# A change to a kernel

A Trainium2 kernel in raw Bass. Each change is traced through the code before it is run; then its result is given, and at the end why.

## The inputs

From the reference program:

~~~python
kernel_name = 'mk_hybrid_d1_jaxref_r8_972ff3'
~~~

The reference program's inputs, by name, type and shape:

~~~text
L0_attn_a_query: float32 [4, 512, 128]
L0_attn_a_W_qkv: float32 [384, 128]
L0_attn_a_b_qkv: float32 [384]
L0_attn_a_W_out: float32 [128, 128]
L0_attn_a_b_out: float32 [128]
L0_attn_a_weight_q: float32 [16, 3, 8]
L0_attn_a_weight_v: float32 [16, 3, 8]
L0_attn_b_Wq: float32 [128, 128]
L0_attn_b_bq: float32 [128]
L0_attn_b_Wk: float32 [128, 128]
L0_attn_b_bk: float32 [128]
L0_attn_b_Wv: float32 [128, 128]
L0_attn_b_bv: float32 [128]
L0_attn_b_Wo: float32 [128, 128]
L0_attn_b_bo: float32 [128]
L0_attn_b_Ws: float32 [16, 128]
L0_attn_b_bs: float32 [16]
L0_ffn_Wg: float32 [128, 8]
L0_ffn_W1: float32 [8, 128, 256]
L0_ffn_W2: float32 [8, 256, 128]
~~~

## The kernel

This version passes the check below. Parts that the changes do not touch are left out, as marked.

~~~python
from contextlib import ExitStack
import concourse.bass as bass
from concourse import mybir
F32 = mybir.dt.float32
F16 = mybir.dt.float16
BF16 = mybir.dt.bfloat16
ALU = mybir.AluOpType
ACT = mybir.ActivationFunctionType
AX_X = mybir.AxisListType.X
P = 128
B, L, D = 4, 512, 128
T = L // P
H, DH = 16, 8
GROUPS, HG = 4, 4
# ... lines 15 to 35 left out
BANDS = [(0, 16, 0), (16, 32, 1), (32, 64, 2), (64, 128, None)]
# ... lines 37 to 39 left out
UNITS = HG * T + HG + HG // 2
# ... lines 41 to 43 left out
PT_RING = 8
SCORE_RING = 3
PART = DH + 1
NG = B * GROUPS
# ... lines 48 to 50 left out
    def link(self, ins):
        self.n += 1
        ins.then_inc(self.sem, 1)
        self.eng.wait_ge(self.sem, self.n)
def qk_at(g):
    return 0 if g else 4
def key_range(t):
    return max(t - 1, 0), min(t + 1, T - 1) + 1
# ... lines 59 to 77 left out
def row_unit(u):
    return min(u // HG, T + 1), u - HG * min(u // HG, T + 1)
def row_of(unit):
    g, u = divmod(unit, UNITS)
    return g * ROWS + min(u // HG, T + 1)
NORM_AT, KV_AT, AGAIN_AT = 9, 13, 20
KV_ONE = 2
PAIR = 2
ROWS_SEL = PAIR * SLOT
MORE_ROUNDS = {(g, u) for g in range(1, 5) for u in range(0, UNITS, 2)} | {(5, u) for u in (0, 2, 4)}
A_PERIOD = 3
LANE_BEFORE = {2: 0, 3: 2}
GATE_SPREAD = ((0, 1, 2, 3, 4, 5),)
IN_RING, Y_RING = 8, 4
# ... lines 92 to 94 left out
class Wave:
    def __init__(self, tag, first, count):
        self.tag, self.first, self.count = tag, first, count
        self.jt = count * T
# ... lines 99 to 101 left out
    def holds(self, b):
        return self.first <= b < self.first + self.count
# ... lines 104 to 106 left out
LATE = Wave("late", 0, 3)
PAIRS = EARLY.first * E
NT_EARLY, NT = EARLY.nt, LATE.nt
WAVE = LATE.count
# ... lines 111 to 119 left out
C_AT = {(0, 11): ("turn", 2), (0, 16): ("turn", 3), (0, 18): ("score",),
        (1, 6): ("qkv", 2, 0), (1, 17): ("qkv", 2, 1), (2, 6): ("qkv", 2, 2), (2, 17): ("qkv", 2, 3),
        (3, 6): ("qkv", 3, 0), (3, 17): ("qkv", 3, 1), (4, 6): ("qkv", 3, 2), (6, 7): ("qkv", 3, 3)}
NORMS_C = {(0, 4): 2, (0, 7): 3}
BIAS_C = {3: 2, 7: 3}
# ... lines 125 to 129 left out
         (8, 16): (1, 0), (9, 16): (1, 1), (10, 16): (1, 2), (11, 16): (1, 3),
         (12, 16): (2, 0), (12, 18): (2, 1), (13, 7): (2, 2), (13, 16): (2, 3)}
NORMS = {(6, 6): 0, (10, 6): 1, (13, 5): 2}
EXPS = {(7, 18): 0, (11, 18): 1, (13, 18): 2}
GATES = {(7, 19): (0, 0), (7, 21): (0, 1), (8, 1): (0, 2), (8, 3): (0, 3), (8, 5): (0, 4), (8, 6): (0, 5),
         (11, 19): (1, 0), (11, 21): (1, 1), (12, 1): (1, 2), (12, 3): (1, 3), (12, 5): (1, 4), (12, 6): (1, 5),
         (13, 19): (2, 0), (13, 21): (2, 1), (14, 1): (2, 2), (14, 3): (2, 3), (14, 5): (2, 4), (14, 6): (2, 5)}
# ... lines 137 to 144 stand in the diff
    for a in range(2, B):
        step = n + 1 - A_PERIOD * (a - 2)
        if (a, step) != (2, 0) and 0 <= step < 7:
            yield step, a
def shared_bank_uses():
    order = [("qk", 0), ("qk", 1), ("kv", 0), ("again", 0)]
    for g in range(NG):
        at = {NORM_AT: ("norm", g - 1)} if g else {KV_ONE: ("kv", 1)}
        if g + 2 < NG:
            at[qk_at(g)], at[KV_AT] = ("qk", g + 2), ("kv", g + 2)
        if g + 1 < NG:
            at[AGAIN_AT] = ("again", g + 1)
        if g == SEL_GROUP:
            at[SEL_AT] = ("sel",)
        for u in range(UNITS):
            if (g, u) in TAILS:
                at[u] = ("tail", *TAILS[g, u])
            if (g, u) in ROUTES:
                at[u] = ("route", ROUTES[g, u])
            if (g, u) in C_AT:
                at[u] = C_AT[g, u]
        order += [at[u] for u in sorted(at)]
    order += [("norm", NG - 1)] + [("tail", B - 1, k) for k in range(4)]
# ... lines 168 to 171 left out
def tiles_ahead(k):
    first = sum(TILES_AHEAD[:k])
    return range(first, first + TILES_AHEAD[k])
def tiles_beside(m, half):
    first = sum(TILES_AHEAD) + sum(TILES_BESIDE[:m])
    middle, last = first + (TILES_BESIDE[m] + 1) // 2, first + TILES_BESIDE[m]
# ... lines 178 to 180 left out
def slot_count(w, slot):
    return len(range(slot, w.nt, Y_RING))
def build(nc, x, w_qv, w_out, haar, haar_inv, chan, rows, w_gate, w1, w2, w_qkv, w_s, w_o,
          ident, band_q, band_k, tri, iota, tie, kshift, out):
    ctx = ExitStack()
    with ctx:
        def sb(name, shape, dt=F32):
            return ctx.enter_context(nc.sbuf_tensor(name, shape, dt))
# ... lines 189 to 197 left out
        ROW = sb("ROW", [P, 5 * D])
# ... lines 199 to 224 left out
        XNT_ALL = sb("XNT_ALL", [P, B * L])
        COMB = sb("COMB", [P, B * T, E])
        QKV = sb("QKV", [P, B * T, 3 * D])
        VG = sb("VG", [P, B, D])
# ... lines 229 to 234 left out
        HXT = sb("HXT", [P, L])
        QS = sb("QS", [P, L])
        VS = sb("VS", [P, L])
        PR = sb("PR", [P, L])
        CS = sb("CS", [P, L])
# ... lines 240 to 259 left out
        GOT = [sb(f"GOT{n}", [P, HG, KV_W]) for n in range(2)]
        GOT_K = [sb(f"GOT_K{n}", [P, HG, K_W]) for n in range(2)]
        VGZ = [sb(f"VGZ{n}", [P, H, SLOT]) for n in range(2)]
        ROOM = [sb(f"ROOM{n}", [P, 2 * L]) for n in range(2)]
        QT1 = [sb(f"QT1{n}", [P, L], F16) for n in range(2)]
        QT2 = [sb(f"QT2{n}", [P, L], F16) for n in range(2)]
        KALL = [sb(f"KALL{n}", [P, KW], F16) for n in range(2)]
        KZ_LATER = [[sb(f"KZ{n}{i}", [P, L]) for i in range(HG)] for n in "BC"]
        KZ = [[r[:, :].bitcast(F16) for r in (QS, VS, PR, HXT)],
# ... lines 269 to 275 stand in the diff
        RD = sb("RD", [P, T * HG, 3])
        NRM = sb("NRM", [P, T * HG, 3, DH])
        AT = sb("AT", [P, T, D])
        ATT = CS
        CHAIN = [(HXT, QS, PR, CS), (KZ_LATER[0][0], KZ_LATER[0][1], KZ_LATER[0][2], KZ_LATER[0][3])]
        U32 = mybir.dt.uint32
        MSK = sb("MSK", [P, LATE.jt, E], BF16)
# ... lines 283 to 293 left out
        QKV_A, QKV_B = (QKV[:, lo:hi, :].rearrange("p n c -> p (n c)") for lo, hi in ((0, LATE.jt), (LATE.jt, B * T)))
# ... lines 295 to 299 left out
        XT_IN = {"late": [QKV_B[:, n * ROW_W:(n + 1) * ROW_W] for n in range(IN_RING)]}
        TH = {"late": [ROOM[0][:, n * HID:(n + 1) * HID] for n in range(2)]}
        WST = {"late": [*KZ_LATER[0], *KZ_LATER[1]]}
        YB = {"late": [[r.rearrange("p (t d) -> p t d", t=T) for r in pair]
                       for pair in ((QS[:, :], VS[:, :]), (PR[:, :], HXT[:, :]), (ROOM[1][:, 0:L], ROOM[1][:, L:2 * L]))]}
        early = QKV[:, EARLY.first * T:B * T, :].rearrange("p n c -> p (n c)")
        YB["early"] = [[early[:, n * L:(n + 1) * L].rearrange("p (t d) -> p t d", t=T) for n in (2 * b, 2 * b + 1)]
                       for b in range(EARLY.count)]
# ... lines 308 to 316 left out
        KV_ROWS = [nc.dram_tensor(f"kv_rows{b}", [L * H, KV_W], F32) for b in range(B)]
# ... lines 318 to 328 left out
        D_BANK = {"early": BANK[3:5], "late": BANK[3:4]}
        IDLE_BANK = BANK[2]
        CHAIN_BANK = [BANK[4:7], (BANK[2], BANK[3], BANK[7])]
        MISC16 = MISC[:, :].bitcast(F16)
        names = """x0_in haar_in first_in x1_in x_in rest_in bias_ready consts_ready
            a_mv a_rstd a_xn a_haar a_haar_s a_qv a_q_s a_prod a_coef a_coef_s a_back a_xb a_x1
            g_mv g_rstd g_xn g_t g_t_s g_logit g_sub g_exp g_comb
# ... lines 336 to 342 stand in the diff
        F = [{n: sem(f"ffn{f}_{n}") for n in ("up", "relu", "square", "square_act", "down", "acc")}
             for f in range(2)]
        R = {w.tag: {n: sem(f"{w.tag}_{n}") for n in
                     """twice mask idx table zeroed scattered tile_id tile_t tile_xt tile_up tile_relu tile_sq tile_down tile_y
                     tile_in0 tile_in1 tile_in2 tile_in3 tile_in4 tile_in5 tile_in6 tile_in7
                     y_out0 y_out1 y_out2 y_out3""".split() + [f"y_in{b}" for b in range(w.count)]}
             for w in (EARLY, LATE)}
        TILE_IN = {w.tag: [R[w.tag][f"tile_in{n}"] for n in range(IN_RING)] for w in (EARLY, LATE)}
        Y_OUT = {w.tag: [R[w.tag][f"y_out{n}"] for n in range(Y_RING)] for w in (EARLY, LATE)}
        Y_IN = {w.tag: [R[w.tag][f"y_in{b}"] for b in range(w.count)] for w in (EARLY, LATE)}
        KEYS_IN = [S["keys_in0"], S["keys_in1"]]
        TOP_KEYS_IN = [S["top_keys_in0"], S["top_keys_in1"]]
        GOT_IN = [S["got0"], S["got1"]]
# ... lines 356 to 358 left out
        def top_spread_done(g):
            return 16 * HG * (g // 2 + 1)
        def got_done(g):
            return 16 * HG * (g // 2 + 1)
        def full(*use):
            return USES[use] + 1
        def free(*use):
            return USES[use]
        def seq(b):
            return slice(b * T, (b + 1) * T)
        def cols(b, t=None):
            return slice(b * L, (b + 1) * L) if t is None else slice(b * L + t * P, b * L + (t + 1) * P)
# ... lines 371 to 399 left out
        def _(sp):
            sp.dma_start(X[:, seq(0), :], x[:, seq(0), :]).then_inc(S["x0_in"], 16)
            sp.dma_start(X[:, seq(1), :], x[:, seq(1), :]).then_inc(S["x1_in"], 16)
# ... lines 403 to 409 left out
            for b in range(2, B):
                sp.dma_start(X[:, seq(b), :], x[:, seq(b), :]).then_inc(S["x_in"], 16)
# ... lines 412 to 423 left out
            def spread(g):
                for i in range(HG):
                    r, a = slice(32 * i, 32 * i + 32), i % 2
                    last = L if a else KS0
                    sp.dma_start(KZ[g % 3][i][r, 0:last], KALL[g % 2][r, 0:last]).then_inc(KEYS_IN[g % 2], 16)
# ... lines 429 to 431 left out
            def spread_top(g):
                for i in range(HG):
                    r = slice(32 * i, 32 * i + 32)
                    sp.dma_start(KZ[g % 3][i][r, TOP_KEYS], KALL[g % 2][r, KS0:KW]).then_inc(TOP_KEYS_IN[g % 2], 16)
            def store_rows(b):
                sp.wait_ge(S["kv_ready"], b + 1)
                rows_b = KV_ROWS[b][:, :].rearrange("(t p h) c -> p t (h c)", t=T, p=P)
                sp.dma_start(rows_b, KV[:, :, :, :].rearrange("p t h c -> p t (h c)")).then_inc(S["kv_stored"], 16)
            def tile_numbers(w, n):
                _, read = nc.values_load_multi_w_load_instructions(
# ... lines 442 to 444 left out
            def tile_load(w, n, row):
                slot = n % IN_RING
# ... lines 447 to 450 left out
                sp.dma_start(XT_IN[w.tag][slot], XS[w.tag][:, :].rearrange("(r p) c -> p r c", p=P)[:, bass.DynSlice(row, 1), :]
                             .rearrange("p r c -> p (r c)")).then_inc(TILE_IN[w.tag][slot], 16)
                sp.dma_start(WST[w.tag][slot][:, :], W12[:, bass.DynSlice(row // w.jt, 1), :].rearrange("p e c -> p (e c)")
                             ).then_inc(TILE_IN[w.tag][slot], 16)
            def results(w):
                for slot in range(Y_RING):
                    sp.wait_ge(Y_OUT[w.tag][slot], 16 * slot_count(w, slot))
# ... lines 458 to 473 left out
            sp.wait_ge(S["misc_free"], free("qk", 0) + 1)
# ... lines 475 to 477 left out
            sp.wait_ge(S["misc_free"], free("qk", 1) + 1)
            spread(1)
            for g in range(NG):
                if g % GROUPS == GROUPS - 1 and g // GROUPS + 1 < B:
                    store_rows(g // GROUPS + 1)
                if g >= 2:
                    sp.wait_ge(S["misc_free"], free("qk", g) + 1)
                    spread(g)
                sp.wait_ge(S["misc_free"], free("kv", g) + 1)
# ... lines 487 to 491 left out
            sp.wait_ge(S["p2_done"], (NG - 2) * UNITS)
            for n in range(NT):
                if n % READ == 0:
                    read = tile_numbers(LATE, n)
                if n == HG:
                    sp.wait_ge(S["p2_done"], (NG - 1) * UNITS)
                tile_load(LATE, n, read[n % READ])
            def store(b):
                sp.dma_start(out[:, seq(b), :], X[:, seq(b), :]).then_inc(S["stored"], 16)
            sp.wait_ge(S["p2_done"], NG * UNITS)
            results(LATE)
            for b in range(WAVE):
                sp.wait_ge(S["x_sum"], EARLY.count + b + 1)
# ... lines 505 to 509 left out
        def _(pool):
            steps = Steps(pool, S["pool_step"])
            link = steps.link
            def rstd(n, b):
                m = stat_set(n, b)
                pool.wait_ge(S[n + "_mv"], b + 1)
                link(nc.gpsimd.tensor_scalar(VE[m][:, :], MV[m][:, :, 1], LN_EPS, None, ALU.add))
# ... lines 517 to 524 left out
            def with_bias(b, row):
                bias = ROW[:, row * D:(row + 1) * D].unsqueeze(1).to_broadcast([P, T, D])
                return nc.gpsimd.tensor_tensor(XB[b % 2][:, :, :], X[:, seq(b), :], bias, ALU.add)
            def stacks(b):
                qst, kst = QST[b % 2], KST[b % 2]
                q, k = heads(QKV[:, seq(b), 0:D]), heads(QKV[:, seq(b), D:2 * D])
                if b >= 2:
                    pool.wait_ge(S["misc_full"], full("again", (b - 1) * GROUPS - 1))
                    nc.gpsimd.memset(qst[:, :, :, SHIFT:SHIFT + 3], 0.0)
                pool.wait_ge(S["stack_hi"], b + 1)
                nc.gpsimd.tensor_tensor(qst[:, :, :, 2 * DH:3 * DH], q, qst[:, :, :, 0:DH], ALU.subtract)
                nc.gpsimd.tensor_tensor(kst[:, :, :, DH:2 * DH], k, kst[:, :, :, 0:DH], ALU.subtract).then_inc(S["stack"], 1)
            def key_rows(b):
                pool.wait_ge(S["stack"], b + 1)
# ... lines 539 to 550 stand in the diff
                odd = VG[64:128, b, :].rearrange("p (m two d) -> p m two d", two=2, d=DH)[:, :, 1, :]
                pair = vgz[:, :, :].rearrange("p (m two) c -> p m two c", two=2)
# ... lines 553 to 564 stand in the diff
                        bounds_check=L * H - 1, oob_is_err=False).then_inc(GOT_IN[g % 2], 16)
            def gathered(g):
                pool.wait_ge(GOT_IN[g % 2], got_done(g))
                if g >= 3:
                    pool.wait_ge(S["pv_done"], (g - 3) * ROWS + T + 1)
                if g >= 2:
                    pool.wait_ge(S["misc_full"], full("kv", g - 2))
                nc.gpsimd.tensor_copy(VSEL[g % 3][:, :, PART:PART + DH], GOT[g % 2][:, :, K_W:K_W + DH])
                nc.gpsimd.tensor_copy(GOT_K[g % 2][:, :, :], GOT[g % 2][:, :, 0:K_W]).then_inc(S["got_k"], 1)
            def attended(g):
                pool.wait_ge(S["misc_free"], free("norm", g) + 1)
                link(nc.gpsimd.tensor_tensor(SUM2[:, :, :], NRM[:, :, 0, :], NRM[:, :, 1, :], ALU.add))
                c = g % GROUPS * HG * DH
                o = AT[:, :, c:c + HG * DH].rearrange("p t (i d) -> p t i d", i=HG)
                two = SUM2[:, :, :].rearrange("p (t i) d -> p t i d", t=T)
                third = NRM[:, :, 2, :].rearrange("p (t i) d -> p t i d", t=T)
                nc.gpsimd.tensor_tensor(o, two, third, ALU.add).then_inc(S["att_done"], 1)
            def scatter(w, b, n):
                j, k = w.row_tiles(b).start + n // 2, n % 2
                if n == 0:
                    pool.wait_ge(R[w.tag]["zeroed"], 16)
                    pool.wait_ge(R[w.tag]["idx"], b - w.first + 1)
                    pool.wait_ge(R[w.tag]["twice"], b - w.first + 1)
# ... lines 588 to 593 stand in the diff
                if w is EARLY:
                    pool.wait_ge(R[w.tag]["tile_id"], n + 1)
                i = n if w is EARLY else slot
                nc.gpsimd.indirect_dma_start(
                    YT[w.tag][:, :], bass.IndirectOffsetOnAxis(ap=IDY[w.tag][:, i:i + 1], axis=0), YST[w.tag][slot], None,
                    bounds_check=2 * w.jt * P - 1, oob_is_err=False).then_inc(Y_OUT[w.tag][slot], 16)
            nc.gpsimd.memset(ZERO[:, :], 0.0).then_inc(S["zero_ready"], 1)
# ... lines 601 to 607 left out
            for b in range(2):
                with_bias(b, 0).then_inc(S["a_xb"], 1)
# ... lines 610 to 620 left out
            for b in range(2, B):
                pool.wait_ge(S["a_x1"], b - 1)
                with_bias(b, 0).then_inc(S["a_xb"], 1)
# ... lines 624 to 635 left out
            for b in range(2, B):
                for n in range(2 * T):
                    scatter(EARLY, b, n)
                    if (b, n) == (2, T - 1):
                        rstd("c", 0)
            stacks(0)
            rstd("c", 1)
            for n in range(NT_EARLY):
                tile_out(EARLY, n)
                if n == ROWS_TILE:
                    key_rows(0)
            for slot in range(Y_RING):
                pool.wait_ge(Y_OUT["early"][slot], 16 * slot_count(EARLY, slot))
# ... lines 649 to 687 stand in the diff
                if n == tiles_ahead(1)[-1]:
                    rstd("t", B - 1)
        @block.scalar
        def _(act):
            def a_step(s, a):
                hxt, qs, _, cs = CHAIN[a == 1]
                bank = CHAIN_BANK[a == 1]
                if s == 0:
                    act.wait_ge(S["a_haar"], a + 1)
                    nc.scalar.copy(hxt[:, :], bank[0][:, :]).then_inc(S["a_haar_s"], 1)
                elif s == 1:
                    act.wait_ge(S["a_qv"], 2 * a + 1)
                    src = bank[1][:, :].rearrange("p (t c) -> p t c", t=T)
                    dst = qs[:, :].rearrange("p (t c) -> p t c", t=T)
                    for lo, hi, w in BANDS:
                        if w is None:
                            nc.scalar.copy(dst[:, :, lo:hi], src[:, :, lo:hi]).then_inc(S["a_q_s"], 1)
                        else:
                            nc.scalar.activation(dst[:, :, lo:hi], src[:, :, lo:hi], ACT.Identity, scale=WPROD[:, w:w + 1],
                                                 bias=BQV[:, 0:1] if w == 0 else 0.0)
                elif s == 2:
                    act.wait_ge(S["a_coef"], a + 1)
                    nc.scalar.copy(cs[:, :], bank[0][:, :]).then_inc(S["a_coef_s"], 1)
# ... lines 711 to 719 left out
            def c_turned(c):
                if c >= EARLY.first:
                    act.wait_ge(S["misc_full"], full("turn", c))
                    nc.scalar.copy(XNT_ALL[:, cols(c)], MISC[:, :]).then_inc(S["misc_free"], 1)
# ... lines 724 to 726 left out
            def scores_out(w):
                if w:
                    act.wait_ge(S["misc_full"], full("score"))
# ... lines 730 to 732 left out
                nc.scalar.activation(SC[0:ROWS_SEL, 0:LH], MISC[0:ROWS_SEL, 0:LH], ACT.Identity,
                                     bias=BS[0:ROWS_SEL, 0:1]).then_inc(S["misc_free" if w else "sel_score_s"], 1)
            def tail(b, k):
                if k == 0:
                    act.wait_ge(S["misc_full"], full("tail", b, 0))
                    nc.scalar.activation(ATT[:, :], MISC[:, :], ACT.Copy, scale=1.0 / 3.0).then_inc(S["misc_free"], 1)
                elif k == 2:
                    act.wait_ge(S["misc_full"], full("tail", b, 2))
                    nc.scalar.copy(XNT_ALL[:, cols(b)], MISC[:, :]).then_inc(S["misc_free"], 1)
# ... lines 742 to 744 left out
            def t_exp(b):
                act.wait_ge(S["misc_free"], free("tail", b, 3) + 1)
# ... lines 747 to 767 left out
            def queries_qk(g):
                act.wait_ge(S["misc_full"], full("qk", g))
# ... lines 770 to 774 left out
            def global_keys_qk(g):
                nc.scalar.activation(KALL[g % 2][:, KG0:KS0], MISC16[:, L:L + N_GLOBAL], ACT.Identity,
                                     bias=KSH[:, GLOBAL:GLOBAL + 1]).then_inc(S["misc_free"], 1)
# ... lines 778 to 789 left out
            def tile_y(w, n):
                slot = n % Y_RING
                act.wait_ge(R[w.tag]["tile_down"], n + 1)
                if n >= Y_RING:
                    act.wait_ge(Y_OUT[w.tag][slot], 16 * (n // Y_RING))
# ... lines 795 to 810 left out
            def c_stored(c, t):
                act.wait_ge(S["misc_full"], full("qkv", c, t))
# ... lines 813 to 815 left out
                last.then_inc(S["misc_free"], 1)
            def stack_first_parts(b):
                if b >= EARLY.first:
                    act.wait_ge(S["c_bias"], b - EARLY.first + 1)
# ... lines 820 to 826 left out
            def value_first_parts(b):
                if b >= 2:
                    act.wait_ge(S["pv_done"], (b - 1) * GROUPS * ROWS)
# ... lines 830 to 833 left out
                if b:
                    act.wait_ge(S["kv_stored"], 16 * b)
# ... lines 836 to 892 left out
            def transposed_again(g):
                act.wait_ge(S["misc_full"], full("again", g))
                nc.scalar.copy(QT2[g % 2][:, :], MISC16[:, 0:L]).then_inc(S["misc_free"], 1)
            def probability(g, u):
                r, n = row_unit(u)
                u += g * UNITS
                act.wait_ge(S["p2_done"], u + 1)
                if u >= PT_RING:
                    act.wait_ge(S["pv_done"], row_of(u - PT_RING) + 1)
                lo, hi = key_range(r) if r < T else (0, T)
                w = (hi - lo) * P
                nc.scalar.activation(PT[u % PT_RING][:, 0:w], P2_BANK[u % SCORE_RING][:, 0:w], ACT.Exp,
                                     scale=SCALE).then_inc(S["exp_done"], 1)
            def outputs(g):
                act.wait_ge(S["pv_done"], (g + 1) * ROWS)
                if g:
                    act.wait_ge(S["misc_full"], full("norm", g - 1))
                nc.scalar.copy(OS[:, :], OUT_BANK[:, :]).then_inc(S["out_s"], 1)
# ... lines 911 to 964 left out
        def _(dve):
# ... lines 966 to 988 left out
            def gate_part(n, b, part):
# ... lines 990 to 1010 left out
                elif part == 4:
# ... lines 1012 to 1016 left out
                    else:
                        weights(COMB[:, seq(b), :]).then_inc(S[n + "_comb"], 1)
# ... lines 1019 to 1086 left out
            def tile_y(w, n):
                slot, row = n % Y_RING, XT_IN[w.tag][n % IN_RING]
                dve.wait_ge(R[w.tag]["tile_down"], n + 1)
                if n >= Y_RING:
                    dve.wait_ge(Y_OUT[w.tag][slot], 16 * (n // Y_RING))
# ... lines 1092 to 1094 left out
            def add_experts(w, b):
# ... lines 1096 to 1099 left out
                nc.vector.tensor_tensor(x, x, YB[w.tag][i][1], ALU.add).then_inc(S["x_sum"], 1)
            def a_step(s, a):
                _, qs, pr, _ = CHAIN[a == 1]
                bank = CHAIN_BANK[a == 1]
                if s == 1:
# ... lines 1105 to 1108 left out
                    hi = BANDS[0][1]
                    nc.vector.scalar_tensor_tensor(out=pr[:, :, 0:hi], in0=v[:, :, 0:hi], scalar=BQV[:, 1:2],
                                                   in1=q[:, :, 0:hi], op0=ALU.add, op1=ALU.mult)
                    nc.vector.tensor_tensor(pr[:, :, hi:P], v[:, :, hi:P], q[:, :, hi:P], ALU.mult).then_inc(S["a_prod"], 1)
                elif s == 3:
                    dve.wait_ge(S["a_back"], a + 1)
                    dve.wait_ge(S["a_xb"], a + 1)
                    nc.vector.tensor_tensor(X[:, seq(a), :], bank[1][:, :].rearrange("p (t d) -> p t d", t=T),
                                            XB[a % 2][:, :, :], ALU.add).then_inc(S["a_x1"], 1)
# ... lines 1118 to 1126 left out
            def c_add(c, t):
                dve.wait_ge(S["c_qkv"], c * (T + 1) + t + 1)
                if t < T:
                    nc.vector.tensor_tensor(QKV[:, c * T + t, :], c_bank(c, t)[:, 0:3 * D], ROW[:, D:4 * D],
                                            ALU.add).then_inc(S["c_stored"], 1)
                else:
                    nc.vector.tensor_tensor(VG[64:128, c, :], c_bank(c, T)[64:128, 0:D], ROW[64:128, 3 * D:4 * D],
                                            ALU.add).then_inc(S["c_stored"], 1)
            def tail(b, k):
                if k == 1:
                    dve.wait_ge(S["misc_full"], full("tail", b, 1))
                    dve.wait_ge(S["t_xb"], b + 1)
                    nc.vector.tensor_tensor(X[:, seq(b), :], MISC[:, :].rearrange("p (t d) -> p t d", t=T), XB[b % 2][:, :, :],
                                            ALU.add).then_inc(S["misc_free"], 1)
                    dve.wait_ge(S["misc_free"], free("tail", b, 1) + 1)
# ... lines 1142 to 1144 left out
                elif k == 3:
                    dve.wait_ge(S["misc_full"], full("tail", b, 3))
# ... lines 1147 to 1150 left out
            def picks(w, count):
                sc, sw = SC[0:ROWS_SEL, 0:LH], SW[0:ROWS_SEL, 0:LH]
                for n in range(taken[w], min(taken[w] + count, PICKS)):
                    k, step = divmod(n, 3)
                    if n == 0 and w:
                        dve.wait_ge(S["misc_free"], free("score") + 1)
# ... lines 1157 to 1172 left out
            def row_choice(w, bank, freed):
# ... lines 1174 to 1178 left out
                if freed:
                    last.then_inc(S["misc_free"], 1)
                    dve.wait_ge(S["misc_free"], free("sel") + 1)
# ... lines 1182 to 1186 left out
                nc.vector.scalar_tensor_tensor(out=CHOSEN[:, places], in0=TOKEN[:, :, :].rearrange("p s h -> p (s h)"), scalar=float(H),
                                               in1=PLACE[:, places], op0=ALU.mult, op1=ALU.add).then_inc(S["sel_done"], 1)
            def chosen_keys(g):
                dve.wait_ge(S["misc_full"], full("kv", g))
                if g >= 2:
                    dve.wait_ge(TOP_KEYS_IN[g % 2], top_spread_done(g - 2))
                nc.vector.tensor_scalar(KALL[g % 2][:, KS0:KW], MISC16[:, 0:K_TOP], KSH[:, TOP:TOP + 1], None,
                                        ALU.add).then_inc(S["misc_free"], 1)
            def maximum(g, w):
# ... lines 1196 to 1199 left out
                if t < T:
                    lo, hi = key_range(t)
# ... lines 1202 to 1215 left out
            def divide(g):
                dve.wait_ge(S["misc_full"], full("norm", g))
                if g:
                    dve.wait_ge(S["att_done"], g)
# ... lines 1220 to 1222 left out
                nc.vector.tensor_tensor(NRM[:, :, :, :], v[:, :, :, 0:DH],
                                        RD[:, :, :].unsqueeze(3).to_broadcast([P, T * HG, 3, DH]),
                                        ALU.mult).then_inc(S["misc_free"], 1)
# ... lines 1226 to 1318 left out
            for g in range(NG):
                for u in range(UNITS):
# ... lines 1321 to 1331 left out
                    if (g, u) in SLOTS_AT:
                        a = SLOTS_AT[g, u]
                        dve.wait_ge(S["misc_full"], full("route", a))
                        slots(LATE, a, MISC).then_inc(S["misc_free"], 1)
                        dve.wait_ge(S["misc_free"], free("route", a) + 1)
# ... lines 1337 to 1339 left out
                    if (g, u) == (SEL_GROUP, SEL_AT + 1):
                        dve.wait_ge(S["misc_full"], full("sel"))
# ... lines 1342 to 1386 left out
        def _(pe):
            mm = nc.tensor.matmul
# ... lines 1389 to 1396 left out
            def a_step(s, a):
                hxt, _, pr, cs = CHAIN[a == 1]
                bank = CHAIN_BANK[a == 1]
# ... lines 1400 to 1406 left out
                elif s == 1:
# ... lines 1408 to 1410 left out
                    for n in range(2):
                        mm(bank[1 + n][:, :], WQV[:, n * D:(n + 1) * D], hxt[:, :], start=True, stop=True).then_inc(S["a_qv"], 1)
# ... lines 1413 to 1417 left out
                elif s == 3:
                    pe.wait_ge(S["a_coef_s"], a + 1)
                    mm(bank[1][:, :], HINV[:, :], cs[:, :], start=True, stop=True).then_inc(S["a_back"], 1)
# ... lines 1421 to 1433 left out
            def c_turn(c):
                if c >= EARLY.first:
                    pe.wait_ge(S["misc_free"], free("turn", c))
# ... lines 1437 to 1439 left out
                last.then_inc(S["misc_full" if c >= EARLY.first else "c_t"], 1)
            def c_qkv(c, t):
                if c >= EARLY.first:
                    pe.wait_ge(S["misc_free"], free("qkv", c, t))
# ... lines 1444 to 1449 left out
                if t == global_at(c):
                    lo = global_column(c)
                    last = mm(c_bank(c, t)[64:128, lo:lo + D], XNT_ALL[:, c * L:c * L + N_GLOBAL], WQKV[:, 2 * D:3 * D],
                              start=True, stop=True)
                last.then_inc(S["misc_full" if c >= EARLY.first else "c_qkv"], 1)
            def tail(b, k):
                pe.wait_ge(S["misc_free"], free("tail", b, k))
                if k == 0:
                    pe.wait_ge(S["att_done"], (b + 1) * GROUPS)
# ... lines 1459 to 1468 left out
                last.then_inc(S["misc_full"], 1)
# ... lines 1470 to 1510 left out
            def transpose_stack(dst, src, g):
                c = g % GROUPS * HG
                for t in range(T):
                    last = nc.tensor.transpose(dst[:, t * P:(t + 1) * P], src[:, t, c:c + HG, :].rearrange("p h c -> p (h c)"),
                                               IDH[:, :])
                return last
            def transpose_qk(g):
                pe.wait_ge(S["stack"], g // GROUPS + 1)
                pe.wait_ge(S["misc_free"], free("qk", g))
                transpose_stack(MISC16[:, 0:L], QST[g // GROUPS % 2], g)
                transpose_stack(MISC16[:, L:2 * L], KST[g // GROUPS % 2], g).then_inc(S["misc_full"], 1)
            def up(s, n, b, e):
                for hh in range(HALVES):
# ... lines 1524 to 1526 left out
                    mm(UP_BANK[hh][:, :], W1[:, e, hh * P:(hh + 1) * P], XNT_ALL[:, cols(b)],
                       start=True, stop=True).then_inc(s["up"], 1)
            def keep_busy(bank, n):
                zeros = W12[:, E, :].bitcast(F16)
                for _ in range(n):
                    mm(bank[:, :], zeros[:, 0:P], zeros[:, 0:L], start=True, stop=True)
            def transpose_again(g):
                pe.wait_ge(S["max_done"], (g + 1) * UNITS_Q)
                pe.wait_ge(S["misc_free"], free("again", g))
                transpose_stack(MISC16[:, 0:L], QST[g // GROUPS % 2], g).then_inc(S["misc_full"], 1)
            def turn_keys(g):
                pe.wait_ge(S["got_k"], g + 1)
                pe.wait_ge(S["misc_free"], free("kv", g))
                chosen = GOT_K[g % 2][:, :, :].rearrange("p h c -> p (h c)").bitcast(F16)
                nc.tensor.transpose(MISC16[:, 0:K_TOP], chosen, IDH[:, :]).then_inc(S["misc_full"], 1)
            def p1(g, w):
# ... lines 1543 to 1546 left out
                bank = P1_BANK[v % SCORE_RING]
                q, k = QT1[g % 2], KZ[g % 3][i]
                if t < T:
                    if w == 0:
                        pe.wait_ge(S["misc_free"], free("qk", g) + 1)
                        pe.wait_ge(KEYS_IN[g % 2], spread_done(g))
                    lo, hi = key_range(t)
                    last = mm(bank[:, 0:(hi - lo) * P], q[:, t * P:(t + 1) * P], k[:, lo * P:hi * P], start=True, stop=True)
                elif t == T:
                    if i == 0:
                        pe.wait_ge(TOP_KEYS_IN[g % 2], top_spread_done(g))
                    for s in range(T):
                        last = mm(bank[:, s * K_TOP:(s + 1) * K_TOP], q[:, s * P:(s + 1) * P], k[:, TOP_KEYS], start=True, stop=True)
                else:
                    for s in range(T):
                        last = mm(bank[:, s * GPAIR * N_GLOBAL:(s + 1) * GPAIR * N_GLOBAL], q[:, s * P:(s + 1) * P], k[:, PAIR_KEYS],
                                  start=True, stop=True)
                last.then_inc(S["p1_done"], 1)
            def p2(g, r, n):
                u = g * UNITS + r * HG + n
# ... lines 1567 to 1573 stand in the diff
                        mm(edges, IDB[:, :], BANDK[:, :, :], start=True, stop=False, skip_group_check=True)
                    else:
                        side, q = (1, 1) if r == 0 else (0, T - 2)
                        mm(bank[:, (q - lo) * P:(q - lo + 1) * P], IDB[:, :], BANDK[:, side, :],
                           start=True, stop=False, skip_group_check=True)
                    last = mm(bank[:, 0:(hi - lo) * P], KZ[g % 3][n][:, r * P:(r + 1) * P], QT2[g % 2][:, lo * P:hi * P],
                              start=False, stop=True, skip_group_check=True)
                elif r == T:
                    last = mm(bank[:, :], KZ[g % 3][n][:, TOP_KEYS], QT2[g % 2][:, :], start=True, stop=True)
                else:
                    last = mm(bank[:, :], KZ[g % 3][GPAIR * n][:, PAIR_KEYS], QT2[g % 2][:, :], start=True, stop=True)
                last.then_inc(S["p2_done"], 1)
# ... lines 1586 to 1592 stand in the diff
                    pe.wait_ge(S["out_s"], g)
                par = g // GROUPS % 2
                for n in range(HG):
                    h = g % GROUPS * HG + n
                    out_n = OUT_BANK[32 * n:32 * n + 32, :]
                    if r < T:
                        pt = PT[(u + n) % PT_RING]
                        lo, hi = key_range(r)
                        last = mm(out_n[:, lo * P:hi * P], V32[par][:, r, h, :], pt[:, 0:(hi - lo) * P],
                                  start=(r == 0), stop=False, skip_group_check=True)
                    elif r == T:
                        last = mm(out_n, VSEL[g % 3][:, n, :], PT[(u + n) % PT_RING][:, :],
                                  start=False, stop=False, skip_group_check=True)
                    else:
                        last = mm(out_n, VGZ[par][:, h, :], PT[(u + n // 2) % PT_RING][:, :],
                                  start=False, stop=True, skip_group_check=True)
                last.then_inc(S["pv_done"], 1)
            def norm(g):
                pe.wait_ge(S["out_s"], g + 1)
                pe.wait_ge(S["misc_free"], free("norm", g))
                for t in range(T):
                    last = nc.tensor.transpose(MISC[:, t * P:(t + 1) * P], OS[:, t * P:(t + 1) * P], IDENT[:, :])
                last.then_inc(S["misc_full"], 1)
            def sel_scores(w):
                if w:
                    pe.wait_ge(S["misc_free"], free("score"))
                for s in range(PAIR):
                    x0 = (PAIR * w + s) * L
                    for f in range(2):
                        last = mm(MISC[SLOT * s:SLOT * (s + 1), 0:LH], WS[:, f * H:f * H + SLOT], XNT_ALL[:, x0 + f * LH:x0 + (f + 1) * LH],
                                  start=(f == 0), stop=(f == 1))
                last.then_inc(S["misc_full" if w else "sel_score"], 1)
            def turn_orders(bank):
                for n, rows_n in enumerate((BEST, TSEB)):
                    for k in range(2):
                        lo = (2 * n + k) * ROWS_SEL
                        last = nc.tensor.transpose(bank[:, lo:lo + ROWS_SEL], rows_n[0:ROWS_SEL, k, :], IDENT[0:ROWS_SEL, 0:ROWS_SEL])
# ... lines 1630 to 1652 left out
            for n in range(PAIRS):
# ... lines 1654 to 1676 left out
                for step, a in a_steps(n):
                    a_step(step, a)
# ... lines 1679 to 1692 left out
            pe.wait_ge(R["early"]["idx"], EARLY.count)
# ... lines 1694 to 1725 left out
                p1(1, w)
            pe.wait_ge(S["sel_done"], 1)
            for g in range(NG):
                for u in range(UNITS):
                    r, n = row_unit(u)
                    if u == 0:
                        pe.wait_ge(S["misc_free"], free("again", g) + 1)
# ... lines 1733 to 1741 stand in the diff
                    if g == 0 and u == KV_ONE:
                        turn_keys(1)
                    kind, *which = C_AT.get((g, u), ("none",))
                    if kind == "turn":
                        c_turn(*which)
                    elif kind == "score":
                        sel_scores(1)
                    elif kind == "qkv":
                        c_qkv(*which)
                    if (g, u) == (SEL_GROUP, SEL_AT):
                        pe.wait_ge(S["sel_found"], 2)
                        pe.wait_ge(S["misc_free"], free("sel"))
                        turn_orders(MISC).then_inc(S["misc_full"], 1)
                    if u == NORM_AT and g:
                        norm(g - 1)
                    if (g, u) in ROUTES:
                        a = ROUTES[g, u]
                        pe.wait_ge(R["late"]["mask"], a + 1)
                        pe.wait_ge(S["misc_free"], free("route", a))
                        route(LATE, a, MISC).then_inc(S["misc_full"], 1)
                    if u == KV_AT and g + 2 < NG:
# ... lines 1763 to 1765 left out
                    if u == AGAIN_AT and g + 1 < NG:
                        transpose_again(g + 1)
            pv(NG - 1, T + 1)
            tile_turn(LATE, 0)
            tile_up(LATE, 0)
            norm(NG - 1)
# ... lines 1772 to 1780 left out
            pe.wait_ge(S["misc_free"], free("tail", B - 1, 2) + 1)
            up(s, 0, B - 1, 0)
            tail(B - 1, 3)
            for m in range(DENSE):
# ... lines 1785 to 1794 left out
                for t in range(T):
                    for hh in range(HALVES):
                        last = mm(BANK[down_bank(m)][:, t * P:(t + 1) * P], HID_T[m % 2][hh][:, t * P:(t + 1) * P],
# ... lines 1798 to 1859 left out
~~~

## The check

Each version is built for the chip and then run in the instruction-level simulator with its race detector on. The run must end, and the outputs must be finite and agree with the reference within bounds. A version can fail by a data race, a semaphore race, a deadlock, NaN or inf, wrong values, a read of memory that it has not written, or a refusal by the build. The simulator fills memory that was never written with NaN and refuses most reads of bytes that still belong to an earlier tile.

## Change 1, to the kernel above

~~~diff
--- before.py
+++ after.py
@@ -137,8 +137,21 @@
 ROUTES = {(8, 7): 0, (12, 7): 1, (14, 6): 2}
 SLOTS_AT = {(8, 8): 0, (12, 8): 1, (14, 7): 2}
 TABLE_STEPS = {(14, 11): 0, (14, 14): 1, (14, 17): 2}
-SCATTERS = {9: (0, range(0, 4)), 10: (0, range(4, 8)), 13: (1, range(0, 8)), 14: (2, range(0, 8))}
+SCATTERS = {9: ((0, 0, 3), (0, 1, 8)), 10: ((0, 2, 15), (0, 3, 18)), 11: ((0, 4, 3), (0, 5, 8)), 12: ((0, 6, 3), (0, 7, 8)),
+            13: ((1, 0, 3), (1, 1, 6), (1, 2, 9), (1, 3, 12), (1, 4, 16), (1, 5, 20)),
+            14: ((1, 6, 2), (1, 7, 5), (2, 0, 10), (2, 1, 13), (2, 2, 16), (2, 3, 20)),
+            15: ((2, 4, 2), (2, 5, 5), (2, 6, 8), (2, 7, 11))}
 SEL_GROUP, SEL_AT = 5, 7
+GATHER_EARLY = (0, 1, 2, 3, 4, 6, 7, 8, 10)
+GOT_AT = {0: 8}
+PAIR_AT = 2
+def gather_units(g):
+    return (5, 8, 11, 14) if g == 1 else (2, 5, 8, 11) if g in GATHER_EARLY else (12, 15, 18, 20)
+def selected_rows(g):
+    return tuple(r for r in range(T) if r != 2 or g not in GATHER_EARLY)
+def selects_through(g, r):
+    before = sum(len(selected_rows(a)) for a in range(g)) + sum(a <= r for a in selected_rows(g))
+    return HG // PAIR_AT * before
 def a_steps(n):
     if n < 2:
         yield 5 + n, 1
@@ -269,7 +282,8 @@
               *([r[:, :].bitcast(F16) for r in later] for later in KZ_LATER)]
         VSEL = [sb(f"VSEL{n}", [P, HG, SLOT]) for n in range(3)]
         JUNK = [XN[n][:, :, :].rearrange("p t d -> p (t d)") for n in "ac"]
-        PT = [sb(f"PT{n}", [P, L]) for n in range(PT_RING)]
+        PT_ALL = sb("PT", [P, PT_RING, L])
+        PT = [PT_ALL[:, n, :] for n in range(PT_RING)]
         RELU = PT[0:4]
         HID_T = [PT[4:6], PT[6:8]]
         OS = sb("OS", [P, L])
@@ -336,7 +350,7 @@
             c_mv c_rstd c_xn c_t c_t_s c_qkv c_stored c_bias
             sel_score sel_score_s sel_found sel_t sel_done
             zero_ready act_zero0 act_zero1 act_zero2 heads_zero keys_in0 keys_in1 top_keys_in0 top_keys_in1 stack stack_hi value_hi stack_v kv_ready kv_stored got0 got1 got_k p1_done max_done
-            misc_full misc_free p2_done exp_done pv_done out_s att_done
+            misc_full misc_free p2_done exp_done band_done pv_done out_s att_done
             route x_sum
             t_xb t_mv t_rstd t_xn t_exp t_comb stored dve_step pool_step""".split()
         S = {n: sem(n) for n in names}
@@ -539,12 +553,15 @@
                 pool.wait_ge(S["value_hi"], b + 1)
                 kst = KST[b % 2][:].rearrange("p t h c -> p (t h c)").bitcast(F32).rearrange("p (n c) -> p n c", c=K_W)
                 nc.gpsimd.tensor_copy(KV[:, :, :, 0:K_W].rearrange("p t h c -> p (t h) c"), kst).then_inc(S["kv_ready"], 1)
-            def qkv_bias(b, g):
-                pool.wait_ge(S["misc_free"], free("qkv", b, T - 1) + 1)
-                x = QKV[:, seq(b), :]
-                pool.wait_ge(S["att_done"], g)
-                link(nc.gpsimd.tensor_tensor(VG[64:128, b, :], VG[64:128, b, :], ROW[64:128, 3 * D:4 * D], ALU.add))
-                nc.gpsimd.tensor_tensor(x, x, ROW[:, D:4 * D].unsqueeze(1).to_broadcast([P, T, 3 * D]), ALU.add).then_inc(S["c_bias"], 1)
+            def qkv_bias(b, g, t):
+                x = QKV[:, b * T + t, :]
+                if t == 0:
+                    pool.wait_ge(S["misc_free"], free("qkv", b, T - 1) + 1)
+                    pool.wait_ge(S["att_done"], g)
+                    link(nc.gpsimd.tensor_tensor(VG[64:128, b, :], VG[64:128, b, :], ROW[64:128, 3 * D:4 * D], ALU.add))
+                last = nc.gpsimd.tensor_tensor(x, x, ROW[:, D:4 * D], ALU.add)
+                if t == T - 1:
+                    last.then_inc(S["c_bias"], 1)
             def global_values(b):
                 vgz = VGZ[b % 2]
                 even = QKV[0:64, b * T, 2 * D:3 * D].rearrange("p (m two d) -> p m two d", two=2, d=DH)[:, :, 0, :]
@@ -553,12 +570,14 @@
                 link(nc.gpsimd.tensor_copy(pair[0:64, :, 0, 2 * PART:2 * PART + DH], even))
                 nc.gpsimd.tensor_copy(pair[64:128, :, 1, 2 * PART:2 * PART + DH], odd).then_inc(S["stack_v"], 1)
                 pool.wait_ge(S["stack_v"], b + 1)
-            def gather(g):
-                if g % GROUPS == 0:
-                    pool.wait_ge(S["kv_stored"], 16 * (g // GROUPS + 1))
-                if g >= 2:
-                    pool.wait_ge(S["got_k"], g - 1)
-                for i in range(HG):
+            def gather(g, heads_of=range(HG)):
+                for i in heads_of:
+                    if i == 0 and g % GROUPS == 0:
+                        pool.wait_ge(S["kv_stored"], 16 * (g // GROUPS + 1))
+                    if i == 0 and g >= 2:
+                        pool.wait_ge(S["got_k"], g - 1)
+                    if g >= 3:
+                        pool.wait_ge(S["p2_done"], (g - 3) * UNITS + gather_units(g - 3)[i] + 1)
                     c = g * HG + i
                     nc.gpsimd.indirect_dma_start(
                         GOT[g % 2][:, i, :], None, KV_ROWS[g // GROUPS][:, :], bass.IndirectOffsetOnAxis(ap=CHOSEN[:, c:c + 1], axis=0),
@@ -588,6 +607,22 @@
                 nc.gpsimd.indirect_dma_start(
                     XS[w.tag][:, :], bass.IndirectOffsetOnAxis(ap=IDX[:, k, j:j + 1], axis=0), XROW[w.tag][:, k, j, :], None,
                     bounds_check=w.slots - 1, oob_is_err=False).then_inc(R[w.tag]["scattered"], 16)
+            def late_scatter(g, u):
+                for a, n, at in SCATTERS.get(g, ()):
+                    if at == u:
+                        pool.wait_ge(S["p2_done"], g * UNITS + u + 1)
+                        scatter(LATE, a, n)
+            def select_band(g, u):
+                r, n = row_unit(u)
+                lo, _ = key_range(r)
+                slot = (g * UNITS + u - 1) % PT_RING
+                pool.wait_ge(S["exp_done"], g * UNITS + u + 1)
+                for q, step in ((r - 1, 1), (r + 1, -1)):
+                    if 0 <= q < T:
+                        edge = PT_ALL[:, slot:slot + PAIR_AT, (q - lo) * P:(q - lo + 1) * P]
+                        last = nc.gpsimd.affine_select(edge, edge, [[0, PAIR_AT], [step, P]], ALU.is_ge, 0.0,
+                                                       base=0, channel_multiplier=-step)
+                last.then_inc(S["band_done"], 1)
             def tile_out(w, n):
                 slot = n % Y_RING
                 pool.wait_ge(R[w.tag]["tile_y"], n + 1)
@@ -649,39 +684,42 @@
             global_values(0)
             pool.wait_ge(S["sel_done"], 1)
             gather(0)
+            gathered(0)
             gather(1)
             rstd("c", 2)
             rstd("c", 3)
-            gathered(0)
             gathered(1)
             gather(2)
             for g in range(NG):
-                if g == 1:
-                    for a in range(2):
-                        with_bias(a, 4).then_inc(S["t_xb"], 1)
                 b = g // GROUPS
                 for a in range(WAVE):
                     if (g, a) in ((6, 0), (10, 1), (13, 2)):
                         rstd("t", a)
-                if g % GROUPS == 2 and b and b + 1 < B:
-                    with_bias(b + 1, 4).then_inc(S["t_xb"], 1)
-                if g + 2 < NG:
-                    gathered(g + 2)
-                if g:
-                    attended(g - 1)
-                if g in BIAS_C:
-                    qkv_bias(BIAS_C[g], g)
-                if g % GROUPS == 0 and b + 1 < B:
-                    stacks(b + 1)
-                    key_rows(b + 1)
-                    global_values(b + 1)
-                if g == SEL_GROUP:
-                    pool.wait_ge(S["sel_done"], 2)
-                if g + 3 < NG:
-                    gather(g + 3)
-                if g in SCATTERS:
-                    for n in SCATTERS[g][1]:
-                        scatter(LATE, SCATTERS[g][0], n)
+                for u in range(UNITS):
+                    r, n = row_unit(u)
+                    if r in selected_rows(g) and n % PAIR_AT == PAIR_AT - 1:
+                        select_band(g, u)
+                    if u == GOT_AT.get(g, 4) and g + 2 < NG:
+                        gathered(g + 2)
+                    if u == NORM_AT + 3 and g:
+                        attended(g - 1)
+                    if g == SEL_GROUP and u == gather_units(g)[0]:
+                        pool.wait_ge(S["sel_done"], 2)
+                    if g + 3 < NG and u in gather_units(g):
+                        i = gather_units(g).index(u)
+                        gather(g + 3, range(i, i + 1))
+                    late_scatter(g, u)
+                    if g in BIAS_C and T * HG <= u < T * HG + T:
+                        qkv_bias(BIAS_C[g], g, u - T * HG)
+                    if g == 1 and u in (17, 19):
+                        with_bias((u - 17) // 2, 4).then_inc(S["t_xb"], 1)
+                    if u == 18 and g % GROUPS == 2 and b and b + 1 < B:
+                        with_bias(b + 1, 4).then_inc(S["t_xb"], 1)
+                    if u == 16 and g % GROUPS == 0 and b + 1 < B:
+                        stacks(b + 1)
+                    if u == 18 and g % GROUPS == 0 and b + 1 < B:
+                        key_rows(b + 1)
+                        global_values(b + 1)
             attended(NG - 1)
             for n in range(NT):
                 tile_out(LATE, n)
@@ -1567,7 +1605,11 @@
                 bank = P2_BANK[u % SCORE_RING]
                 if u >= SCORE_RING:
                     pe.wait_ge(S["exp_done"], u - SCORE_RING + 1)
-                if r < T:
+                if r in selected_rows(g):
+                    lo, hi = key_range(r)
+                    last = mm(bank[:, 0:(hi - lo) * P], KZ[g % 3][n][:, r * P:(r + 1) * P], QT2[g % 2][:, lo * P:hi * P],
+                              start=True, stop=True)
+                elif r < T:
                     lo, hi = key_range(r)
                     if 0 < r < T - 1:
                         edges = bank[:, 0:3 * P].rearrange("p (n q) -> p n q", n=3)[:, 0:3:2, :]
@@ -1586,7 +1628,10 @@
             def pv(g, r):
                 count = HG // 2 if r == T + 1 else HG
                 u = g * UNITS + r * HG
-                pe.wait_ge(S["exp_done"], u + count)
+                if r in selected_rows(g):
+                    pe.wait_ge(S["band_done"], selects_through(g, r))
+                else:
+                    pe.wait_ge(S["exp_done"], u + count)
                 if r == T:
                     pe.wait_ge(S["got_k"], g + 1)
                 if r == 0 and g:
@@ -1733,9 +1778,9 @@
                     p2(g, r, n)
                     for v in scored_beside(g, u):
                         p1(*divmod(v, UNITS_Q))
-                    if n == 1 and r:
+                    if r and n == (1 if r == T + 1 else HG - 1):
                         pv(g, r - 1)
-                    elif n == 1 and g:
+                    elif n == 1 and r == 0 and g:
                         pv(g - 1, T + 1)
                     if u == qk_at(g) and g + 2 < NG:
                         transpose_qk(g + 2)
~~~

### Trace

Step 1. Hunks in diff order.
- Constants: `SCATTERS` becomes (batch, n, unit) triples. `GATHER_EARLY`, `GOT_AT`, `PAIR_AT`, `gather_units`, `selected_rows` and `selects_through` are new.
- Eight `PT{n}` tensors become one `PT_ALL` [P, 8, L], and `PT` becomes a list of views.
- Semaphore `band_done` is added.
- `qkv_bias` runs per tile t over QKV, with the VG add only at t == 0, and increments `c_bias` only at the last.
- `gather` goes by head and gains a `p2_done` wait.
- `late_scatter` and `select_band` are new. `select_band` edits PT in place on Pool.
- The Pool schedule becomes a loop over 22 units, and `gathered(0)` moves ahead of `gather(1)`.
- `p2` drops the band matmul for selected rows and writes P2_BANK with `start=True, stop=True`.
- `pv` waits `band_done` for selected rows.
- `pv(g, r-1)` moves from n==1 to n==3, except at r==T+1.

Step 2. Constants and the PT views. UNITS = 16+4+2 = 22. The space is 8·512·4 = 16 KiB per partition, as before. Visible uses such as `PT[u % PT_RING][:, 0:w]` and `HID_T[m % 2][hh][:, t * P:(t + 1) * P]` slice a [P, L] view in the same way. RELU and HID_T remain list slices.

Step 3. Does the pair in `select_band` stay inside the ring? It runs at n = 1 and 3, so u-1 is even, and g·22 is even. The slot is therefore 0, 2, 4 or 6 and `slot:slot + 2` never passes 8. Trips: g=0,u=1 gives slot 0; g=1,u=3 gives (22+2)%8=0; g=15,u=15 gives 344%8=0. `probability` writes units u-1 and u into those slots, as ring index (g·22+u-1)%8 and the next.

Step 4. Are the edge blocks and the sense right? In `p2` the stationary operand is KZ row block r, so partitions are keys and columns are queries. For q=r-1 the distance is 128+p-c; `[step, P]` with step 1 and multiplier -1 keeps c-p ≥ 0, distance at most 128. For q=r+1 the distance is 128+c-p; step -1 and multiplier 1 keep p-c ≥ 0, again at most 128. Column offsets: r=0 has lo=0 and q=1, block 1; r=1 has blocks 0 and 2; r=3 has lo=2 and q=2, block 0. These are the blocks that the removed BANDK matmuls covered (edges 0 and 2, side 1 at q=1, side 0 at q=T-2). Whether the band includes distance exactly 128 rests on the contents of `band_k`, which are not printed. The two sides are at least symmetric.

Step 5. Operand legality. `edge` is a fp32 SBUF view [P, 2, 128], partitions from dim 0, Pool as engine, no PSUM. Output and input are the same elements. The two selects of one call touch different column blocks, so the Pool cross-core hazard does not arise. Unmasked edge scores now pass through Exp. `p1` has no band matmul in its printed lines, so the maximum may cover whole tiles; the reduction lines of `maximum` are left out. A finite value at a masked edge would be replaced by the fill in any case.

Step 6. Data order on PT. ACT writes and increments `exp_done`; Pool waits `g * UNITS + u + 1`, which covers both units of the pair; Pool increments `band_done` on its last select. PE waits `selects_through(g, r)`. For g=0: r=0 gives 2, r=1 gives 4, r=3 gives 6, and r=2 uses `exp_done`. For g=5 (not early): groups 0 to 4 supply 2·15=30, and r=0 gives 32. Pool increments twice per selected row, so 32 is its count after row 0. The overwrite at unit u+8 waits `pv_done` of row_of(u), after the select through PE. Closed by `pe.wait_ge(S["band_done"], ...)`.

Step 7. P2_BANK for selected rows. One matmul of at most 384 fp32 columns with start=True clears the bank's bits and overwrites. The ring wait `exp_done >= u-2` still stands before it. Dropping the seed leaves no stale sum.

Step 8. Does moving `pv` to n==3 lock the exp ring? Exp of unit 8 needs pv row 0, issued after p2(7). p2(7) needs exps through unit 4, and unit 4 needs the previous group's unit 18, row 4, issued after p2(g-1,21). Middle: exp 16 needs row 2, issued after p2(15), which needs exps through 12, hence row 1, issued after p2(11). Late: exp 20 needs row 3, issued after p2(19), which needs exp 16. Group crossing: exp unit 0 needs old unit 14, row 3; unit 6 needs old unit 20, row 5, issued after p2(g,1). The `elif` has r==0, and r==T+1 issues row T at n=1, so each row is issued once. After the loop `pv(NG-1, T+1)` remains.

Step 9. Can Pool hold back a select that PE needs? Of the pv rows with selects, p2(u) needs only ones at least two back, whose selects precede u in Pool's order. `gathered(g+2)` at u=4 needs pv(g-1,4), issued at (g-1,21), and kv(g), turned before. `attended(g-1)` at u=12 needs norm(g-1), issued at u=9, and its divide. PE's kv turn at u=13 needs `got_k` of g+3, from u=4 (u=8 in group 0). At g=5 `sel_done` 2 is awaited at u=12 while the turn is at u=7. No backward edge shows.

Step 10. Gathers. Head i of gather(g+3) is issued at `gather_units(g)[i]` and waits `(g)*22 + unit + 1`, the same unit. `got_k >= g+2` means gathered(g+1), issued a group earlier, so GOT of that parity is free. Early trip: g=0,u=2 needs got_k 2, from gathered(1) before the loop. GOT_IN gets 4·16 per gather, equal to `got_done`, and full counts are awaited. gather(4) at (1,5) waits kv_stored 32. SP reaches `store_rows(1)` after kv(2) at (0,13), and key_rows(1) is at (0,18). For gather(8) key_rows(2) is at (4,18), its use at (5,12).

Step 11. Scatters. n=0..7 occur for each batch: batch 0 in groups 9 to 12, batch 1 in 13 and 14, batch 2 in 14 and 15. (2,0) at (14,10) follows slots at (14,7). The total is still 24. SP's wait on them before the late tile loads is left out; SP owes no group-15 keys by then.

Step 12. Biases. t_xb: 1 and 2 in group 1, 3 at (6,18), 4 at (10,18). XB[0] is rewritten after `rstd("t", 0)` at group 6, which waits t_mv after tail(0,1)'s read. tail(2,1) at (12,18) finds 3. `qkv_bias` at units 16 to 19 of groups 3 and 7 needs only exps through 15, since those groups gather early. ACT's `stack_first_parts` waits `c_bias`. Its call site is left out; a call before unit 15 of group 3 would lock, one later would not.

Step 13. Stacks. `stacks(b+1)` at u=16 and `key_rows` at 18 precede transpose_qk(4) at (2,0). VGZ reuse at group 4 follows `value_hi`, which waits pv_done of the earlier batch.

Step 14. Weighing. No printed line gives a race or a lock. The riskiest new access is Pool's in-place edit of PT between Exp and pv, closed by the `exp_done` wait before it and `band_done` after it. What remains is the unseen ACT placement against the later `c_bias`, and the inclusive edge at distance 128. A pass is the forecast, with a deadlock or wrong values as the lesser possibilities.

Verdict before the run: it passes the check (chance of passing: 77 in 100).

### Result

The version failed with a data race.

~~~text
RaceCondition: Serialization hazard (Pool instruction with Q7 core 4 reading SBUF partitions 64-79 then Pool instruction with Q7 core 0 reading SBUF partitions 64-79): the earlier instruction completes at semaphore $159 >= 128 and engine Pool has only waited for $159 >= 64 when the current instruction issues; two Q7 cores both reading, or both writing, the same 16 SBUF partitions at the same time can corrupt data and hang the Pool engine (seen on trn2 hardware). Make the Pool engine wait for the earlier instruction's completion before it issues the current one.
Earlier instruction:
I-1608 :  PL DMACopy out=[dt.float32@GOT1_set+72:[[96, 128], [1, 24]]] in=[dt.float32@kv_rows0_set:[[24, 8192], [1, 24]], dt.uint32@CHOSEN_set+15:[[64, 128], [1, 1]], R[Pool_val_8191_1606]] queue=qPoolDynamic mode=Copy oob_is_err=False cce_op=AluOpType.bypass single_packet=False ant_dge_precooked=False  update:S[got1]+=16
Current instruction:
I-1621 :  PL TensorCopy wait:S[pool_step]>=23 out=[dt.float32@VGZ1_set+32818:[[512, 64], [64, 8], [1, 8]]] in=[dt.float32@VG_set+32904:[[512, 64], [16, 8], [1, 8]]]  update:S[stack_v]++1
~~~

## Trying a fix

The earlier instruction's `CHOSEN_set+15` and `GOT1_set+72` are head 3 of `gather(3)`, issued at (0,11). Its four DMAs raise `got1` ($159) from 64 to 128; Pool has waited only for `gathered(1)`'s 64. The current one is `global_values(1)`'s odd copy at (0,18). Starting at partition 64, it gives core 0 the partitions core 4 reads for the DMA. Moving gathers before `global_values` set this off; its `link` orders compute, not DMA completion. A repair can supply `gather(g + 3)`'s full count before the odd copy. `qkv_bias` at (3,16) and (7,16) has the same slip on `VG[64:128]`, against `gather(6)` and `gather(10)`; selects of unit 15 are also uncovered there, `att_done` proving only unit 12. Waits here keep the gathers spread.

~~~diff
--- before.py
+++ after.py
@@ -559,4 +559,6 @@
                     pool.wait_ge(S["misc_free"], free("qkv", b, T - 1) + 1)
                     pool.wait_ge(S["att_done"], g)
+                    pool.wait_ge(S["band_done"], selects_through(g, T - 1))
+                    pool.wait_ge(GOT_IN[(g + 3) % 2], got_done(g + 3))
                     link(nc.gpsimd.tensor_tensor(VG[64:128, b, :], VG[64:128, b, :], ROW[64:128, 3 * D:4 * D], ALU.add))
                 last = nc.gpsimd.tensor_tensor(x, x, ROW[:, D:4 * D], ALU.add)
@@ -720,4 +722,5 @@
                     if u == 18 and g % GROUPS == 0 and b + 1 < B:
                         key_rows(b + 1)
+                        pool.wait_ge(GOT_IN[(g + 3) % 2], got_done(g + 3))
                         global_values(b + 1)
             attended(NG - 1)
~~~

Groups 0, 3, 4, 7 and 8 all gather early, so the four heads of `gather(g + 3)` are issued by unit 11 and the full count can arrive before units 16 and 18. `selects_through(g, T - 1)` equals Pool's own increments after unit 15, so neither wait closes a cycle. No space is added. The remaining risk is a fault hidden behind this one, such as the left-out ACT call that waits `c_bias`, or the band's inclusive edge. Chance of passing: 82 in 100.

The patched version passed the check.

The run confirms that the reported pair is gone and that the new waits neither deadlock nor spoil the values; the patched version was not run on a chip. The patch cures the fault. The `band_done` wait and the `qkv_bias` gather wait were not tested alone, so neither is proven necessary. Given up is the overlap of the last heads of `gather(g + 3)` with Pool's bias and `global_values` work. The printed lines show no further place to mend.

## Why change 1 failed

The rule comes from the message: two Q7 cores may not both read, or both write, the same 16 partitions at once, and Pool must wait for the earlier instruction's completion before it issues the other. The GPSIMD page of the Trainium skill adds that consecutive Pool instructions are no barrier between cores.

Before the change, `gathered(g + 2)` drained every issued gather, and `gather(g + 3)` came after `qkv_bias` and `global_values`.

A chip could be harmed too: the message says that the overlap can corrupt data and hang the Pool engine, and calls it seen on trn2 hardware.

The trace in hindsight. No step examined Pool operands that start at partition 64 against Pool work still in flight. Step 5 dismissed the cross-core hazard after comparing only the two selects of one `select_band` call, and for a wrong reason: the hazard goes by 16-partition blocks, so different column blocks do not remove it. Those two selects are safe from it because the operands of both start at partition 0, so each core meets the same partitions in both. Step 10 placed the gathers and counted "GOT_IN gets 4·16 per gather" but did not ask what Pool runs between a gather's issue and its `gathered`. Step 12 looked at `qkv_bias` for its exps and for who waits on `c_bias`, and step 13 looked at `global_values` for VGZ reuse; neither asked about Q7 cores. Step 14's "No printed line gives a race or a lock" is false for the same reason.

The printed code showed the fault: `gather` at units 2 to 11, the copy from `VG[64:128, b, :]` at unit 18, and the next got1 wait only in `gathered(3)`, in group 1. The recounted ring slots, `band_done` values and scatter totals in steps 3, 6 and 11 hold.

To carry over. When a Pool schedule is reordered or interleaved, list each Pool instruction whose operand starts at a partition other than 0. Compare it with the Pool instructions before and after it, indirect DMAs included. Where different cores would both read, both write, or one read what the other wrote, in the same 16 partitions, check that Pool waits for the earlier one's completion before it issues the later one. A removed ordering such as "gather last" counts as a lost wait.
